# Masked softmax attention pooling over variable-length sequences with a two-layer scorer

A Trainium2 kernel in raw Bass, and a series of changes to it. Each change is traced through the code, then its result is given.

The kernel pools 2048 sequences in 57 batches of 36: each batch spreads 200 tokens per sequence over 40 partitions of 5 tokens, with 3 sequences across 120 partitions and 12 groups along the free dimension. SyncE loads a ring of six `tokens` buffers and stores results, VectorE transposes tokens and scores and takes maxima, TensorE runs both layers and the weighted sums, ScalarE runs tanh, exp and the final scaling, and GpSimd adds the masks. The four compute engines run the same step number n on differently lagged batches, with nine peeled steps, a hardware loop in strides of six, and, GpSimd aside, peeled closing steps. Double-buffered SBUF tensors and PSUM banks are guarded by one semaphore per stage, whose count is, for most stages, the number of batches that have passed that stage. Waits named `after` protect a buffer from being rewritten before its reader has finished.

## The reference

~~~python
import numpy as np
import jax
import jax.numpy as jnp
def _softmax(x, axis=-1):
    return jax.nn.softmax(x, axis=axis)
def _gelu(x):
    return jax.nn.gelu(x, approximate=True)
def _silu(x):
    return jax.nn.silu(x)
def _sigmoid(x):
    return jax.nn.sigmoid(x)
def _layernorm(x, axis=-1, eps=1e-05):
    m = jnp.mean(x, axis=axis, keepdims=True)
    v = jnp.var(x, axis=axis, keepdims=True)
    return (x - m) / jnp.sqrt(v + eps)
def _scatter_add(tgt, idx, src, axis=0):
    return tgt.at[idx].add(src)
def _segment_sum(src, seg, n):
    return jax.ops.segment_sum(src, seg, n)
kernel_name = 'mk_rec_standalone_d1_rec_r8_37c588'
def setup_inputs(seed: int=0):
    np.random.seed(seed)
    _w = jnp.asarray
    def _rec_inputs():
        import jax
        import jax.numpy as jnp
        _rk = jax.random.key(seed)
        r_behavior_embs = -0.000161372 + 0.999968 * jax.random.normal(jax.random.fold_in(_rk, 1), (2048, 200, 64), jnp.float32)
        r_pratical_seq_len = jax.random.randint(jax.random.fold_in(_rk, 2), (2048,), 1, 201, jnp.int32)
        return (r_behavior_embs, r_pratical_seq_len)
    r_behavior_embs, r_pratical_seq_len = _rec_inputs()
    def _L0_rec_setup():
        import jax, jax.numpy as jnp
        import numpy as np
        N, L, D, A, K = (1024, 200, 64, 5, 4)
        key = jax.random.key(seed)
        k1, k2, k3, k4, k5, k6 = jax.random.split(key, 6)
        return {'behavior_embs': jax.random.normal(k1, (N, L, D), dtype=jnp.float32), 'pratical_seq_len': jax.random.randint(k2, (N,), 1, L + 1), 'W1_w': jax.random.normal(k3, (A, D), dtype=jnp.float32) * (1.0 / np.sqrt(D)), 'W1_b': jax.random.normal(k4, (A,), dtype=jnp.float32) * 0.01, 'W2_w': jax.random.normal(k5, (K, A), dtype=jnp.float32) * (1.0 / np.sqrt(A)), 'W2_b': jax.random.normal(k6, (K,), dtype=jnp.float32) * 0.01}
    _L0_rec_all = _L0_rec_setup()
    _L0_rec_in = {k: v for k, v in _L0_rec_all.items() if k in ('W1_w', 'W1_b', 'W2_w', 'W2_b')}
    del _L0_rec_all
    return {'r_behavior_embs': r_behavior_embs, 'r_pratical_seq_len': r_pratical_seq_len, 'L0_rec_W1_w': _L0_rec_in['W1_w'], 'L0_rec_W1_b': _L0_rec_in['W1_b'], 'L0_rec_W2_w': _L0_rec_in['W2_w'], 'L0_rec_W2_b': _L0_rec_in['W2_b']}
def reference(r_behavior_embs, r_pratical_seq_len, L0_rec_W1_w, L0_rec_W1_b, L0_rec_W2_w, L0_rec_W2_b):
    import jax
    import jax.numpy as jnp
    def _L0_rec_ref(behavior_embs, pratical_seq_len, W1_w, W1_b, W2_w, W2_b):
        import jax, jax.numpy as jnp
        import numpy as np
        N, L, D, A, K = (1024, 200, 64, 5, 4)
        n, l, d = behavior_embs.shape
        valid = jnp.arange(l) < pratical_seq_len[:, None]
        h = behavior_embs
        s = jnp.tanh(jnp.einsum('nld,ad->nla', h, W1_w) + W1_b)
        s = jnp.einsum('nla,ka->nlk', s, W2_w) + W2_b
        s = jnp.where(valid[:, :, None], s, -jnp.inf)
        s = jnp.swapaxes(s, -1, -2)
        e = jnp.exp(s - jnp.max(s))
        denom = jnp.sum(e, axis=-1, keepdims=True)
        p = e / jnp.where(denom == 0, 1.0, denom)
        return jnp.einsum('nkl,nld->nkd', p, h)
    y = _L0_rec_ref(r_behavior_embs, r_pratical_seq_len, L0_rec_W1_w, L0_rec_W1_b, L0_rec_W2_w, L0_rec_W2_b)
    return y
_drawn_inputs = setup_inputs
def setup_inputs(seed=0):
    import zlib
    import numpy as np
    out = dict(_drawn_inputs(seed))
    spreads = {}
    factors = {'L0_rec_W1_b': 8.0, 'L0_rec_W2_b': 8.0}
    for name, (base, spread) in spreads.items():
        noise = np.random.default_rng([zlib.crc32(name.encode()), seed]).standard_normal(out[name].shape)
        drawn = base * np.exp(spread * noise) if base else spread * noise
        out[name] = jnp.asarray(drawn.astype(out[name].dtype))
    for name, factor in factors.items():
        out[name] = (out[name] * factor).astype(out[name].dtype)
    return out
~~~

## The kernel

This version passes the check below.

~~~python
import concourse.bass as bass
from concourse import mybir
from contextlib import ExitStack
F32 = mybir.dt.float32
I32 = mybir.dt.int32
ALU = mybir.AluOpType
ACT = mybir.ActivationFunctionType
AX = mybir.AxisListType
N, L, D = 2048, 200, 64
A, K = 5, 4
P = 128
Q = 32
NQ = P // Q
SPAN = 40
T = L // SPAN
I = P // SPAN
PU = SPAN * I
G = 12
SLOTS = G * T
BS = G * I
NB = -(-N // BS)
LAST = N - BS
AGAIN = NB * BS - N
J = NQ
NJ = SLOTS // J
PAIRS = G // 2
SINGLES = G - 2 * NQ
ROWS = I * K
HB = D // Q
SH = 8
RING = 6
HALF = RING // 2
STORES = 16 * G
POOL_STORES = (3, 4)
LAG = 3
PEELED = LAG + RING
BIG = 1e30
EARLY = 6
assert SINGLES == NQ and SLOTS % J == 0 and (NB - PEELED) % RING == 0 and LAST >= 0 and D == 2 * Q
C_SAMPLE = 0
C_ONES = C_SAMPLE + I + 1
C_SEL = C_ONES + 2 * ROWS
C_W1 = C_SEL + 2 * 2 * T * K
C_W2 = C_W1 + NQ
C_TOKEN = C_W2 + 2 * NQ * J * 2
C_START = C_TOKEN + T
C_EYE = C_START + 1
C_ALL = C_EYE + P
R_HIDDEN = 0
R_HOLDS = R_HIDDEN + P
R_ALL = R_HOLDS + I * P
def shape_constants(np):
    c = np.zeros((P, C_ALL), np.float32)
    few = np.zeros((A, R_ALL), np.float32)
    p = np.arange(P)
    used = p < PU
    for i in range(I):
        here = used & (p // SPAN == i)
        c[:, C_SAMPLE + i] = np.where(here, 0.0, -BIG)
        few[0, R_HOLDS + i * P:R_HOLDS + (i + 1) * P] = here
        for g in range(2):
            c[:, C_ONES + g * ROWS + i * K:C_ONES + g * ROWS + (i + 1) * K] = here[:, None]
    for q in range(NQ):
        c[Q * q:Q * q + Q, C_W1 + q] = 1
    row, tile = p % Q, p // Q
    for g in range(2):
        for k in range(K):
            paired = (row < 2 * ROWS) & (row // ROWS == g) & (row % K == k)
            single = (row < ROWS) & (tile % 2 == g) & (row % K == k)
            for t in range(T):
                c[:, C_SEL + (t * 2 + g) * K + k] = paired
                c[:, C_SEL + ((T + t) * 2 + g) * K + k] = single
    for h in range(2):
        for q in range(NQ):
            for j in range(J):
                rows = slice(Q * j + A * q, Q * j + A * q + A)
                c[rows, C_W2 + (h * NQ + q) * 2 * J + (j // 2) * 4 + h * 2 + j % 2] = 1
    c[:, C_TOKEN:C_TOKEN + T] = np.arange(T) + 0.5
    c[:, C_START] = np.where(used, -T * (p % SPAN), 0)
    c[:, C_EYE:C_EYE + P] = np.eye(P)
    rows = p[row < NQ * A]
    few[rows % Q % A, R_HIDDEN + rows] = 1
    return c, few
def attention_pooling(nc, h, seq_len, w1, b1, w2, b2, consts, few_consts, zeros, out):
    out_rows = out.rearrange("n k d -> (n k) d")
    def batch_of(first):
        return h[bass.ds(first, BS)].rearrange("(g i) (r t) d -> (i r) g (t d)", i=I, t=T)
    with ExitStack() as ctx:
        def sb(name, shape, dt=F32):
            return ctx.enter_context(nc.sbuf_tensor(name, shape, dt))
        def ps(name, width):
            return ctx.enter_context(nc.psum_tensor(name, [P, 512], F32))
        def sem(name):
            return ctx.enter_context(nc.semaphore(name))
        tokens = [sb(f"tokens{r}", [P, SLOTS * D]) for r in range(RING)]
        tokens_t = [sb(f"tokens_t{x}", [P, SLOTS * D]) for x in range(2)]
        hidden = [sb(f"hidden{x}", [P, NJ * Q]) for x in range(2)]
        scores = [sb(f"scores{x}", [P, J * 2 * SH * K]) for x in range(2)]
        missing = sb("missing", [P, SLOTS])
        token_mask = [sb(f"token_mask{x}", [P, SLOTS]) for x in range(2)]
        biased = sb("biased", [P, SLOTS * K])
        masked = [sb(f"masked{x}", [P, SLOTS * K + 1]) for x in range(2)]
        row_max = [sb(f"row_max{x}", [P, 1]) for x in range(2)]
        top = [sb(f"top{x}", [P, 1]) for x in range(2)]
        exp_bias = [sb(f"exp_bias{x}", [P, I + 1]) for x in range(2)]
        weights = [sb(f"weights{x}", [P, SLOTS * ROWS]) for x in range(2)]
        weights_plain = [sb(f"weights_plain{x}", [P, SLOTS * K]) for x in range(2)]
        all_sums = sb("all_sums", [P, 2 * 2 * T * K])
        own_sums = sb("own_sums", [P, 2 * 2 * T * K])
        denom = sb("denom", [P, 2])
        denom_safe = sb("denom_safe", [P, 2])
        inverse = [sb(f"inverse{x}", [P, 2]) for x in range(2)]
        pooled = [sb(f"pooled{x}", [P, HALF, 3 * D]) for x in range(2)]
        lengths = sb("lengths", [1, N], I32)
        lengths_f = sb("lengths_f", [1, N])
        left = sb("left", [P, (NB + 1) * G])
        const = sb("const", [P, C_ALL])
        few_const = sb("few_const", [A, R_ALL])
        w1_rows = sb("w1_rows", [A, D])
        w2_b1_turned = sb("w2_b1_turned", [A, K + 1])
        w1_stat = sb("w1_stat", [P, HB * NQ * A])
        w2_stat = sb("w2_stat", [P, 2 * P])
        b1_rows = sb("b1_rows", [P, 1])
        b2_all = sb("b2_all", [P, K])
        layer1 = [ps(f"layer1_{x}", 512) for x in range(2)]
        layer2 = [ps(f"layer2_{x}", 512) for x in range(2)]
        sums = [ps(f"sums{x}", 512) for x in range(2)]
        denoms = [ps(f"denoms{x}", 512) for x in range(2)]
        loaded = [sem(f"loaded{r}") for r in range(RING)]
        loaded_first = [sem(f"loaded_first{j}") for j in range(J)]
        stored = [sem(f"stored{x}") for x in range(2)]
        last_stored = sem("last_stored")
        last_stored_pool = sem("last_stored_pool")
        small_loaded = sem("small_loaded")
        lengths_loaded = sem("lengths_loaded")
        b2_loaded = sem("b2_loaded")
        cleared = sem("cleared")
        zeros_loaded = sem("zeros_loaded")
        sides_cleared = sem("sides_cleared")
        left_ready = sem("left_ready")
        lengths_ready = sem("lengths_ready")
        lengths_spread = sem("lengths_spread")
        weights_spread = sem("weights_spread")
        stationary_ready = sem("stationary_ready")
        transposed = sem("transposed")
        layer1_done = sem("layer1_done")
        hidden_ready = sem("hidden_ready")
        layer2_done = sem("layer2_done")
        scores_ready = sem("scores_ready")
        missing_ready = sem("missing_ready")
        mask_ready = sem("mask_ready")
        biased_ready = sem("biased_ready")
        masked_ready = sem("masked_ready")
        row_max_ready = sem("row_max_ready")
        max_spread = sem("max_spread")
        top_ready = sem("top_ready")
        exp_bias_ready = sem("exp_bias_ready")
        weights_ready = sem("weights_ready")
        denoms_done = sem("denoms_done")
        sums_done = sem("sums_done")
        all_sums_ready = sem("all_sums_ready")
        own_sums_ready = sem("own_sums_ready")
        denom_ready = sem("denom_ready")
        denom_safe_ready = sem("denom_safe_ready")
        inverse_ready = sem("inverse_ready")
        pooled_ready = sem("pooled_ready")
        CLEARS = 2 * 2 + 2 + 1
        SMALL = 5 * 16
        whole = (NB - 1) * G
        rest = (whole - EARLY * G) // 2
        left_parts = [[(0, EARLY * G, 0)],
                      [(EARLY * G, rest, EARLY * BS)],
                      [(EARLY * G + rest, rest, EARLY * BS + rest * I), (whole, G, LAST)]]
        ind_rows = const[:, C_ONES:C_ONES + 2 * ROWS]
        stationary1 = w1_stat[:, :].rearrange("p (b m) -> p b m", b=HB)
        stationary2 = w2_stat[:, :].rearrange("p (h m) -> p h m", h=2)
        def after(eng, s, count):
            if not isinstance(count, int) or count > 0:
                eng.wait_ge(s, count)
        def steps(eng, work, end, peeled_end=0):
            loop_end = NB - peeled_end
            for n in range(PEELED):
                work(n, n % RING, n // RING)
            with eng.Fori(0, (loop_end - PEELED) // RING) as i:
                for u in range(PEELED, PEELED + RING):
                    work(i * RING + u, u % RING, i + u // RING)
            for n in range(loop_end, end):
                work(n, n % RING, n // RING)
        def store(eng, half, slot, n, first, signal, groups=range(G), skipped=0):
            dst = out_rows[bass.ds(first * K, n * BS * K)].rearrange("(s g r) d -> g r s d", s=n, g=G)
            for g in groups:
                c, row, col = (g // 2, g % 2 * ROWS, g % 2 * D) if g < 2 * NQ else (g - 2 * NQ, 0, 2 * D)
                skip = max(skipped - g * I, 0) * K
                if skip < ROWS:
                    src = pooled[half][Q * c + row + skip:Q * c + row + ROWS, slot:slot + n, col:col + D]
                    eng.dma_start(dst[g, skip:ROWS], src).then_inc(signal, 16)
        block = ctx.enter_context(nc.Block())
        @block.sync
        def _(sp):
            def load(r, first):
                sp.dma_start(tokens[r][0:PU, :].rearrange("p (g n) -> p g n", g=G),
                             batch_of(first)).then_inc(loaded[r], 16)
            def load_part(j):
                g = G // J
                sp.dma_start(tokens[0][0:PU, j * NJ * D:(j + 1) * NJ * D].rearrange("p (g n) -> p g n", g=g),
                             batch_of(0)[:, j * g:(j + 1) * g, :]).then_inc(loaded_first[j], 16)
            load_part(0)
            load_part(1)
            sp.dma_start(const[:, :], consts).then_inc(small_loaded, 16)
            sp.dma_start(few_const[:, :], few_consts).then_inc(small_loaded, 16)
            load_part(2)
            load_part(3)
            for b in range(1, RING):
                sp.wait_ge(sides_cleared, b)
                load(b, b * BS)
            with sp.Fori(0, NB // RING - 1) as i:
                for u in range(RING):
                    sp.wait_ge(sums_done, i * RING + (u + 1))
                    load(u, (i * RING + (RING + u)) * BS)
                    if u % HALF == HALF - 1:
                        sp.wait_ge(pooled_ready, i * RING + (u + 1))
                        store(sp, u // HALF, 0, HALF, (i * RING + (u - HALF + 1)) * BS, stored[u // HALF])
            for b in range(NB // RING * RING, NB):
                sp.wait_ge(sums_done, b - RING + 1)
                load(b % RING, min(b * BS, LAST))
            for b in range(NB // RING * RING - RING + HALF - 1, NB - 1, HALF):
                sp.wait_ge(pooled_ready, b + 1)
                store(sp, b % RING // HALF, 0, HALF, (b - HALF + 1) * BS, stored[b % RING // HALF])
            sp.wait_ge(pooled_ready, NB - 1)
            store(sp, 0, 0, HALF - 1, (NB - HALF) * BS, last_stored, groups=range(G - POOL_STORES[0]))
            sp.wait_ge(pooled_ready, NB)
            store(sp, 0, HALF - 1, 1, LAST, last_stored, groups=range(G - POOL_STORES[1]), skipped=AGAIN)
            sp.wait_ge(stored[0], STORES * (NB // RING))
            sp.wait_ge(stored[1], STORES * (NB // RING))
            sp.wait_ge(last_stored, 16 * (2 * G - sum(POOL_STORES) - AGAIN // I))
        @block.gpsimd
        def _(pool):
            edge = P - Q
            for r in range(1, RING):
                nc.gpsimd.memset(tokens[r][edge:P, :], 0.0).then_inc(sides_cleared, 1)
            pool.wait_ge(sides_cleared, RING - 1)
            pool.wait_ge(cleared, CLEARS)
            pool.wait_ge(b2_loaded, 16)
            pool.wait_ge(small_loaded, SMALL)
            def count_missing(b):
                nc.gpsimd.tensor_tensor(
                    missing[:, :].rearrange("p (c t g) -> p c t g", c=PAIRS, t=T),
                    left[:, bass.ds(b * G, G)].rearrange("p (c g) -> p c g", g=2).unsqueeze(2).to_broadcast(
                        [P, PAIRS, T, 2]),
                    const[:, C_TOKEN:C_TOKEN + T].unsqueeze(1).unsqueeze(3).to_broadcast([P, PAIRS, T, 2]),
                    ALU.subtract).then_inc(missing_ready, 1)
            def make_mask(x):
                nc.gpsimd.tensor_scalar(token_mask[x][:, :], missing[:, :], 0.0, 2 * BIG,
                                        ALU.min, ALU.mult).then_inc(mask_ready, 1)
            def select_sums(b):
                pool.wait_ge(all_sums_ready, b + 1)
                after(pool, denom_ready, b)
                nc.gpsimd.tensor_tensor(own_sums[:, :], all_sums[:, :], const[:, C_SEL:C_SEL + 4 * T * K],
                                        ALU.mult).then_inc(own_sums_ready, 1)
            def mask_scores(b, r, turn):
                x = r % 2
                pool.wait_ge(scores_ready, b + 1)
                nc.gpsimd.tensor_tensor(
                    biased[:, :].rearrange("p (h s k) -> p h s k", h=J // 2, k=K),
                    scores[x][:, :].rearrange("p (h s k) -> p h s k", h=J // 2, k=K)[:, :, 0:2 * NJ, :],
                    b2_all[:, :].unsqueeze(1).unsqueeze(1).to_broadcast([P, J // 2, 2 * NJ, K]), ALU.add
                ).then_inc(biased_ready, 1)
                pool.wait_ge(biased_ready, b + 1)
                pool.wait_ge(mask_ready, b + 1)
                after(pool, weights_ready, b - 1)
                nc.gpsimd.tensor_tensor(
                    masked[x][:, 0:SLOTS * K].rearrange("p (s k) -> p s k", k=K),
                    biased[:, :].rearrange("p (s k) -> p s k", k=K),
                    token_mask[x][:, :].unsqueeze(2).to_broadcast([P, SLOTS, K]), ALU.add
                ).then_inc(masked_ready, 1)
                if isinstance(b, int) and b + 1 == EARLY:
                    pool.wait_ge(left_ready, 3)
                count_missing(b + 1)
                pool.wait_ge(missing_ready, b + 2)
                after(pool, masked_ready, b)
                if not isinstance(b, int) or b >= 1:
                    select_sums(b - 1)
                make_mask(1 - x)
                pool.wait_ge(top_ready, b + 1)
                nc.gpsimd.tensor_tensor(exp_bias[x][:, :], const[:, C_SAMPLE:C_SAMPLE + I + 1],
                                        top[x][:, 0:1].to_broadcast([P, I + 1]),
                                        ALU.subtract).then_inc(exp_bias_ready, 1)
            pool.wait_ge(left_ready, 1)
            count_missing(0)
            pool.wait_ge(missing_ready, 1)
            make_mask(0)
            steps(pool, mask_scores, NB)
            select_sums(NB - 1)
            pool.wait_ge(pooled_ready, NB - 1)
            store(pool, 0, 0, HALF - 1, (NB - HALF) * BS, last_stored_pool, groups=range(G - POOL_STORES[0], G))
            pool.wait_ge(pooled_ready, NB)
            store(pool, 0, HALF - 1, 1, LAST, last_stored_pool, groups=range(G - POOL_STORES[1], G))
            pool.wait_ge(last_stored_pool, 16 * sum(POOL_STORES))
        @block.vector
        def _(dve):
            for banks, width in ((layer1, NJ * Q), (denoms, 4 * T * K)):
                for bank in banks:
                    nc.vector.memset(bank[:, 0:width], 0.0).then_inc(cleared, 1)
            for x in range(2):
                nc.vector.memset(masked[x][:, SLOTS * K:], -BIG / 10).then_inc(cleared, 1)
            nc.vector.memset(left[:, NB * G:], 0.0).then_inc(cleared, 1)
            dve.wait_ge(cleared, CLEARS)
            dve.wait_ge(lengths_loaded, 16)
            nc.vector.tensor_copy(lengths_f[:, :], lengths[:, :]).then_inc(lengths_ready, 1)
            def place_weights():
                dve.wait_ge(small_loaded, SMALL)
                dve.wait_ge(weights_spread, 1)
                nc.vector.tensor_copy(b1_rows[:, :], layer1[1][:, HB * A + K:HB * A + K + 1]).then_inc(stationary_ready, 1)
                nc.vector.tensor_tensor(
                    w1_stat[:, :].rearrange("p (b q a) -> p b q a", b=HB, q=NQ),
                    layer1[1][:, 0:HB * A].rearrange("p (b a) -> p b a", b=HB).unsqueeze(2).to_broadcast([P, HB, NQ, A]),
                    const[:, C_W1:C_W1 + NQ].unsqueeze(1).unsqueeze(3).to_broadcast([P, HB, NQ, A]),
                    ALU.mult).then_inc(stationary_ready, 1)
                places = 2 * NQ * J * 2
                nc.vector.tensor_tensor(
                    w2_stat[:, :].rearrange("p (m k) -> p m k", k=K),
                    layer1[1][:, HB * A:HB * A + K].unsqueeze(1).to_broadcast([P, places, K]),
                    const[:, C_W2:C_W2 + places].unsqueeze(2).to_broadcast([P, places, K]),
                    ALU.mult).then_inc(stationary_ready, 1)
            def transpose_tokens(r, first, end):
                cols = slice(first * NJ * D, end * NJ * D)
                nc.vector.transpose(tokens_t[r % 2][:, cols], tokens[r][:, cols]).then_inc(transposed, 1)
            def invert(m, y):
                dve.wait_ge(denom_safe_ready, m + 1)
                after(dve, pooled_ready, m - 1)
                nc.vector.reciprocal(inverse[y][:, :], denom_safe[:, :]).then_inc(inverse_ready, 1)
            def step(n, r, turn):
                x, y = r % 2, (r + 1) % 2
                steady = not isinstance(n, int)
                tokens_here = steady or n < NB
                scores_here = steady or 2 <= n < NB + 2
                denoms_here = steady or 3 <= n
                if scores_here:
                    dve.wait_ge(layer2_done, n - 1)
                    after(dve, masked_ready, n - 3)
                    nc.vector.transpose(
                        scores[x][:, :].rearrange("p (m s k) -> p s m k", m=J, s=SH),
                        layer2[x][:, 0:SH * Q].rearrange("p (s m k) -> p s m k", s=SH, m=J)).then_inc(scores_ready, 1)
                if steady or 4 <= n <= NB:
                    invert(n - 4, x)
                if tokens_here:
                    if steady or n:
                        dve.wait_ge(loaded[r], turn * 16 if r == 0 else turn * 16 + 16)
                    else:
                        dve.wait_ge(zeros_loaded, 16)
                        dve.wait_ge(loaded_first[0], 16)
                        dve.wait_ge(loaded_first[1], 16)
                    after(dve, layer1_done, n - 1)
                    transpose_tokens(r, 0, 2)
                    if not steady and n == 0:
                        place_weights()
                if scores_here:
                    dve.wait_ge(masked_ready, n - 1)
                    nc.vector.reduce_max(row_max[x][:, :], masked[x][:, :], AX.X).then_inc(row_max_ready, 1)
                if tokens_here:
                    if not steady and n == 0:
                        dve.wait_ge(loaded_first[2], 16)
                    transpose_tokens(r, 2, 3)
                if scores_here:
                    dve.wait_ge(max_spread, n - 1)
                    nc.vector.reduce_max(top[x][:, :], layer2[x][:, SH * Q:SH * Q + P], AX.X).then_inc(top_ready, 1)
                if denoms_here:
                    dve.wait_ge(own_sums_ready, n - 2)
                    nc.vector.reduce_sum(denom[:, :], own_sums[:, :].rearrange("p (r s) -> p r s", r=2),
                                         AX.X).then_inc(denom_ready, 1)
                if tokens_here:
                    if not steady and n == 0:
                        dve.wait_ge(loaded_first[3], 16)
                    transpose_tokens(r, 3, 4)
                if denoms_here:
                    dve.wait_ge(denom_ready, n - 2)
                    after(dve, inverse_ready, n - 3)
                    nc.vector.scalar_tensor_tensor(denom_safe[:, :], denom[:, :], 0.0, denom[:, :],
                                                   ALU.is_equal, ALU.add).then_inc(denom_safe_ready, 1)
                if not steady and n >= NB:
                    invert(n - 3, y)
            steps(dve, step, NB + LAG)
        @block.tensor
        def _(pe):
            def spread_lengths(part, bank):
                at = left_parts[part][0][0]
                for col, n, first in left_parts[part]:
                    for i in range(I):
                        last = nc.tensor.matmul(bank[:, col - at:col - at + n],
                                                few_const[0:1, R_HOLDS + i * P:R_HOLDS + (i + 1) * P],
                                                lengths_f[0:1, first + i:first + i + I * (n - 1) + 1:I],
                                                start=(i == 0), stop=(i == I - 1))
                last.then_inc(lengths_spread, 1)
            def first_layer(n, x):
                after(pe, hidden_ready, n - 1)
                for j in range(J):
                    half = tokens_t[x][:, j // 2 * 2 * NJ * D:(j // 2 + 1) * 2 * NJ * D].rearrange(
                        "p (c g t b r) -> p g b c t r", g=2, t=T, b=HB, r=Q)
                    if j % 2 == 0:
                        pe.wait_ge(transposed, n * 3 + (1 if j == 0 else 3))
                    for b in range(HB):
                        last = nc.tensor.matmul(layer1[x][Q * j:Q * j + NQ * A, 0:NJ * Q], stationary1[:, b, :],
                                                half[:, j % 2, b], start=(b == 0), stop=(b == HB - 1),
                                                tile_position=(0, Q * j))
                last.then_inc(layer1_done, 1)
            def denominators(b, x):
                pe.wait_ge(weights_ready, b + 1)
                after(pe, all_sums_ready, b - 1)
                plain = weights_plain[x][:, :].rearrange("p (c s) -> p c s", c=PAIRS)
                for c in range(NQ):
                    single = NQ + c // 2
                    last = nc.tensor.matmul(denoms[x][Q * c:Q * c + 2 * ROWS, 0:4 * T * K], ind_rows,
                                            plain[:, c:single + 1:single - c, :],
                                            start=True, stop=True, tile_position=(0, Q * c))
                last.then_inc(denoms_done, 1)
            def sums_of_pairs(b, r, x, slots):
                if 0 in slots:
                    after(pe, pooled_ready, b - 1)
                buf = tokens[r][:, :].rearrange("p (c g t d) -> p c g t d", c=PAIRS, g=2, t=T)
                w = weights[x][:, :].rearrange("p (c t m) -> p c t m", c=PAIRS, t=T)
                for t in slots:
                    for c in range(NQ):
                        nc.tensor.matmul(sums[x][Q * c:Q * c + 2 * ROWS, 0:2 * D], w[:, c, t, :], buf[:, c, :, t, :],
                                         start=(t == 0), stop=(t == T - 1), tile_position=(0, Q * c))
            def sums_of_singles(r, x):
                buf = tokens[r][:, :].rearrange("p (c g t d) -> p c g t d", c=PAIRS, g=2, t=T)
                w = weights[x][:, :].rearrange("p (c t m) -> p c t m", c=PAIRS, t=T)
                for t in range(T):
                    for c in range(NQ):
                        pair, g = NQ + c // 2, c % 2
                        last = nc.tensor.matmul(sums[x][Q * c:Q * c + ROWS, 2 * D:3 * D],
                                                w[:, pair, t, g * ROWS:(g + 1) * ROWS], buf[:, pair, g, t, :],
                                                start=(t == 0), stop=(t == T - 1), tile_position=(0, Q * c))
                last.then_inc(sums_done, 1)
            def spread_max(b, x):
                pe.wait_ge(row_max_ready, b + 1)
                nc.tensor.transpose(layer2[x][:, SH * Q:SH * Q + P], row_max[x][:, 0:1].to_broadcast([P, P]),
                                    const[:, C_EYE:C_EYE + P]).then_inc(max_spread, 1)
            def second_layer(n, x):
                pe.wait_ge(hidden_ready, n + 1)
                after(pe, top_ready, n - 1)
                for half, n_slots in ((0, SH), (1, NJ - SH)):
                    last = nc.tensor.matmul(layer2[x][:, 0:n_slots * Q], stationary2[:, half, :],
                                            hidden[x][:, half * SH * Q:(half * SH + n_slots) * Q],
                                            start=(half == 0), stop=(half == 1))
                last.then_inc(layer2_done, 1)
            def step(n, r, turn):
                x = r % 2
                steady = not isinstance(n, int)
                layers = steady or n < NB
                summed = steady or n >= 2
                last_layers = not steady and n == NB - 1
                ahead = T if steady or n < NB - 1 else 3 if last_layers else 2
                if layers:
                    first_layer(n, x)
                if not steady and n == 0:
                    spread_lengths(1, sums[0])
                    spread_lengths(2, sums[1])
                    pe.wait_ge(left_ready, 1)
                if not steady and n == 2:
                    pe.wait_ge(left_ready, 3)
                if summed:
                    denominators(n - 2, x)
                    sums_of_pairs(n - 2, (r - 2) % RING, x, range(ahead))
                if steady or 1 <= n < NB + 1:
                    spread_max(n - 1, 1 - x)
                if last_layers:
                    second_layer(n, x)
                if summed:
                    if ahead < T:
                        sums_of_pairs(n - 2, (r - 2) % RING, x, range(ahead, T))
                    sums_of_singles((r - 2) % RING, x)
                if layers and not last_layers:
                    second_layer(n, x)
            pe.wait_ge(cleared, CLEARS)
            pe.wait_ge(small_loaded, SMALL)
            for b in range(HB):
                for q in range(NQ):
                    nc.tensor.matmul(layer1[1][Q * q:Q * q + Q, b * A:(b + 1) * A], w1_rows[:, b * Q:(b + 1) * Q],
                                     const[0:A, C_EYE:C_EYE + A], start=True, stop=True, tile_position=(0, Q * q))
            nc.tensor.matmul(layer1[1][:, HB * A:HB * A + K + 1], few_const[:, R_HIDDEN:R_HIDDEN + P],
                             w2_b1_turned[:, :], start=True, stop=True).then_inc(weights_spread, 1)
            pe.wait_ge(lengths_ready, 1)
            spread_lengths(0, layer2[0])
            pe.wait_ge(stationary_ready, 3)
            steps(pe, step, NB + 2, peeled_end=RING)
        @block.scalar
        def _(act):
            act.dma_start(lengths[:, :], seq_len.unsqueeze(0)).then_inc(lengths_loaded, 16)
            act.dma_start(tokens[0][PU:P, :], zeros).then_inc(zeros_loaded, 16)
            act.dma_start(w1_rows[:, :], w1).then_inc(small_loaded, 16)
            with nc.allow_non_contiguous_dma(reason="a few weights"):
                act.dma_start(w2_b1_turned[:, 0:K], w2.rearrange("k a -> a k")).then_inc(small_loaded, 16)
                act.dma_start(w2_b1_turned[:, K:], b1.unsqueeze(1)).then_inc(small_loaded, 16)
            act.dma_start(b2_all[:, :], b2.unsqueeze(0).to_broadcast([P, K])).then_inc(b2_loaded, 16)
            def keep_left(part, bank):
                at = left_parts[part][0][0]
                end = left_parts[part][-1][0] + left_parts[part][-1][1]
                act.wait_ge(lengths_spread, part + 1)
                nc.scalar.activation(left[:, at:end], bank[:, 0:end - at],
                                     ACT.Identity, bias=const[:, C_START:C_START + 1]).then_inc(left_ready, 1)
            act.wait_ge(small_loaded, SMALL)
            keep_left(0, layer2[0])
            act.wait_ge(stationary_ready, 3)
            def step(n, r, turn):
                x, y = r % 2, (r + 1) % 2
                if not isinstance(n, int) or 1 <= n < NB + 1:
                    act.wait_ge(layer1_done, n)
                    after(act, layer2_done, n - 2)
                    nc.scalar.activation(hidden[y][:, :], layer1[y][:, 0:NJ * Q], ACT.Tanh,
                                         bias=b1_rows[:, 0:1]).then_inc(hidden_ready, 1)
                if isinstance(n, int) and n == 1:
                    keep_left(1, sums[0])
                    keep_left(2, sums[1])
                if not isinstance(n, int) or 3 <= n:
                    act.wait_ge(denoms_done, n - 2)
                    after(act, own_sums_ready, n - 3)
                    nc.scalar.copy(all_sums[:, :], denoms[y][:, 0:4 * T * K]).then_inc(all_sums_ready, 1)
                if not isinstance(n, int) or 2 <= n < NB + 2:
                    act.wait_ge(exp_bias_ready, n - 1)
                    after(act, sums_done, n - 3)
                    source = masked[x][:, 0:SLOTS * K].rearrange("p (s k) -> p s k", k=K)
                    for i in range(I):
                        nc.scalar.activation(
                            weights[x][:, :].rearrange("p (s i k) -> p s i k", i=I, k=K)[:, :, i, :],
                            source, ACT.Exp, bias=exp_bias[x][:, i:i + 1])
                    nc.scalar.activation(weights_plain[x][:, :], masked[x][:, 0:SLOTS * K], ACT.Exp,
                                         bias=exp_bias[x][:, I:I + 1]).then_inc(weights_ready, 1)
                if not isinstance(n, int) or 3 <= n:
                    act.wait_ge(sums_done, n - 2)
                    act.wait_ge(inverse_ready, n - 2)
                    half, slot = (r - LAG) % RING // HALF, (r - LAG) % HALF
                    after(act, stored[half], (turn - (1 if r < LAG else 0)) * STORES)
                    for part, cols in enumerate((slice(0, 2 * D), slice(2 * D, 3 * D))):
                        ins = nc.scalar.activation(pooled[half][:, slot, cols], sums[y][:, cols], ACT.Copy,
                                                   scale=inverse[y][:, part:part + 1])
                    ins.then_inc(pooled_ready, 1)
            steps(act, step, NB + LAG)
_INS = ["r_behavior_embs", "r_pratical_seq_len", "L0_rec_W1_w", "L0_rec_W1_b", "L0_rec_W2_w", "L0_rec_W2_b"]
def kernel(**inputs):
    import numpy as _np
    import concourse.bacc as _bacc
    from concourse import mybir as _mybir
    from concourse.bass_utils import run_bass_kernel_spmd as _run
    nc = _bacc.Bacc("TRN2", target_bir_lowering=False, num_devices=1)
    arrays = {f"in_{name}_dram": _np.ascontiguousarray(inputs[name]) for name in _INS}
    arrays["in_consts_dram"], arrays["in_few_consts_dram"] = shape_constants(_np)
    arrays["in_zeros_dram"] = _np.zeros((P - PU, SLOTS * D), _np.float32)
    args = [nc.dram_tensor(name, a.shape, _mybir.dt.from_np(a.dtype), kind="ExternalInput").ap()
            for name, a in arrays.items()]
    args.append(nc.dram_tensor("out_0_dram", (N, K, D), F32, kind="ExternalOutput").ap())
    attention_pooling(nc, *args)
    r = _run(nc, [arrays], core_ids=[0])
    return r.results[0]["out_0_dram"]
~~~

## The check

Each version is built for the chip and then run in the instruction-level simulator with its race detector on. The run must end, and the outputs must be finite and agree with the reference within bounds. A version can fail by a data race (a PSUM bank conflict among them), a semaphore race, a deadlock, NaN or inf, wrong values, a read of memory that it has not written, or a refusal by the build. The simulator fills memory that was never written with NaN and refuses most reads of bytes that still belong to an earlier tile.

## Change 1, to the kernel above

~~~diff
--- before.py
+++ after.py
@@ -107,6 +107,7 @@
         weights_plain = [sb(f"weights_plain{x}", [P, SLOTS * K]) for x in range(2)]
         all_sums = sb("all_sums", [P, 2 * 2 * T * K])
         own_sums = sb("own_sums", [P, 2 * 2 * T * K])
+        added = sb("added", [P, 2 * 2 * T * K])
         denom = sb("denom", [P, 2])
         denom_safe = sb("denom_safe", [P, 2])
         inverse = [sb(f"inverse{x}", [P, 2]) for x in range(2)]
@@ -254,7 +255,7 @@
                                         ALU.min, ALU.mult).then_inc(mask_ready, 1)
             def select_sums(b):
                 pool.wait_ge(all_sums_ready, b + 1)
-                after(pool, denom_ready, b)
+                after(pool, denom_ready, b * 2)
                 nc.gpsimd.tensor_tensor(own_sums[:, :], all_sums[:, :], const[:, C_SEL:C_SEL + 4 * T * K],
                                         ALU.mult).then_inc(own_sums_ready, 1)
             def mask_scores(b, r, turn):
@@ -364,16 +365,12 @@
                 if scores_here:
                     dve.wait_ge(max_spread, n - 1)
                     nc.vector.reduce_max(top[x][:, :], layer2[x][:, SH * Q:SH * Q + P], AX.X).then_inc(top_ready, 1)
-                if denoms_here:
-                    dve.wait_ge(own_sums_ready, n - 2)
-                    nc.vector.reduce_sum(denom[:, :], own_sums[:, :].rearrange("p (r s) -> p r s", r=2),
-                                         AX.X).then_inc(denom_ready, 1)
                 if tokens_here:
                     if not steady and n == 0:
                         dve.wait_ge(loaded_first[3], 16)
                     transpose_tokens(r, 3, 4)
                 if denoms_here:
-                    dve.wait_ge(denom_ready, n - 2)
+                    dve.wait_ge(denom_ready, (n - 2) * 2)
                     after(dve, inverse_ready, n - 3)
                     nc.vector.scalar_tensor_tensor(denom_safe[:, :], denom[:, :], 0.0, denom[:, :],
                                                    ALU.is_equal, ALU.add).then_inc(denom_safe_ready, 1)
@@ -516,6 +513,12 @@
                     act.wait_ge(denoms_done, n - 2)
                     after(act, own_sums_ready, n - 3)
                     nc.scalar.copy(all_sums[:, :], denoms[y][:, 0:4 * T * K]).then_inc(all_sums_ready, 1)
+                    act.wait_ge(own_sums_ready, n - 2)
+                    after(act, denom_safe_ready, n - 3)
+                    for part in range(2):
+                        cols = slice(part * 2 * T * K, (part + 1) * 2 * T * K)
+                        nc.scalar.activation(added[:, cols], own_sums[:, cols], ACT.Copy,
+                                             accum_out=denom[:, part:part + 1]).then_inc(denom_ready, 1)
                 if not isinstance(n, int) or 2 <= n < NB + 2:
                     act.wait_ge(exp_bias_ready, n - 1)
                     after(act, sums_done, n - 3)
~~~

The sum of `own_sums` into `denom` moves from a VectorE `reduce_sum` to two ScalarE Copy activations with `accum_out`, and `denom_ready` now rises by two per batch. Two things are to be checked: whether ScalarE's wait on `own_sums_ready` ahead of the exponentials can always be met by `select_sums`, and whether every wait on `denom_ready` and `denom_safe_ready` orders the accesses to `own_sums` and `denom`.

In step n ScalarE, past its tanh, copies into `all_sums`, raising `all_sums_ready` to n - 2, and then runs `act.wait_ge(own_sums_ready, n - 2)`. That count comes from `select_sums(n - 3)`, inside `mask_scores(n - 2)` or, for step 59, after GpSimd's loop. Ahead of it GpSimd needs `weights_ready` n - 3 and `denom_ready` 2(n - 3), from ScalarE's steps n - 2 and n - 1, and `scores_ready` n - 1. The last is VectorE's step n, behind `layer2_done` n - 1 from TensorE's step n - 2, which used `weights_ready` n - 3 and, from the head of ScalarE's step n - 1, `hidden_ready` n - 1. Nothing in this chain needs the exponentials of step n, so the wait can be met.

GpSimd rewrites `own_sums` for batch b only at `denom_ready` 2b, after both Copies of every earlier batch. ScalarE rewrites `denom` only at `denom_safe_ready` n - 3, raised after VectorE read the previous batch. VectorE had itself waited for `denom_ready` 2(n - 3), so the earlier writes of `added` are finished too. Within a batch the Copies write columns 0:40 and 40:80. VectorE's last wait is 114, twice 57 batches. Every access is ordered.

Verdict: it passes the check.

Result: the version passed the check.

## Change 2, on top of change 1

~~~diff
--- before.py
+++ after.py
@@ -107,7 +107,7 @@
         weights_plain = [sb(f"weights_plain{x}", [P, SLOTS * K]) for x in range(2)]
         all_sums = sb("all_sums", [P, 2 * 2 * T * K])
         own_sums = sb("own_sums", [P, 2 * 2 * T * K])
-        added = sb("added", [P, 2 * 2 * T * K])
+        added = sb("added", [P, 2 * T * K])
         denom = sb("denom", [P, 2])
         denom_safe = sb("denom_safe", [P, 2])
         inverse = [sb(f"inverse{x}", [P, 2]) for x in range(2)]
@@ -516,8 +516,7 @@
                     act.wait_ge(own_sums_ready, n - 2)
                     after(act, denom_safe_ready, n - 3)
                     for part in range(2):
-                        cols = slice(part * 2 * T * K, (part + 1) * 2 * T * K)
-                        nc.scalar.activation(added[:, cols], own_sums[:, cols], ACT.Copy,
+                        nc.scalar.activation(added[:, :], own_sums[:, part * 2 * T * K:(part + 1) * 2 * T * K], ACT.Copy,
                                              accum_out=denom[:, part:part + 1]).then_inc(denom_ready, 1)
                 if not isinstance(n, int) or 2 <= n < NB + 2:
                     act.wait_ge(exp_bias_ready, n - 1)
~~~

The scratch buffer `added` is halved, and both ScalarE Copy activations that sum `own_sums` into `denom` now write their elementwise output to the same columns of it. Two things are to be checked: whether the two writes of `added`, within a batch and between batches, are ordered as the race detector requires, and whether each `accum_out` column of `denom` depends only on its own half of `own_sums`.

`added` is now 40 columns wide, and both trips of `for part in range(2)` write `added[:, :]`. Ahead of the first trip stand `act.wait_ge(own_sums_ready, n - 2)` and `after(act, denom_safe_ready, n - 3)`. The second count is raised by VectorE after it waited for twice as many `denom_ready` increments, so a new batch's first write follows both writes of the batch before.

Between the two trips there is no wait at all. The first Copy ends with `.then_inc(denom_ready, 1)`, yet ScalarE never waits on `denom_ready`. The Trainium skill's page on ScalarE's activation LUTs says that back-to-back ACTIVATEs overlap, so queue order does not mean that the first has finished. At n = 3, the first batch, the second Copy therefore writes 40 columns that the first may still be writing: an unordered write after write on `added`.

The sums themselves are separate: columns 0:40 of `own_sums` go to `denom` column 0 and 40:80 to column 1. No line reads `added`, so a chip would lose nothing; the race detector's rule is what is broken.

Verdict: it fails with a data race.

Result: the version failed with a data race.

~~~text
RaceCondition: Single-core race (core 0)
WRITE(added) without proper synchronization with prior op WRITE(added) which is Activation instruction #18, but this WRITE is only synchronized with Activation instructions through #17.
Prior Instruction I-2450 : ACT Activation wait:S[own_sums_ready]>=1 out=[dt.float32@added_set:[[40, 128], [1, 40]], dt.float32@denom_set:[[2, 128], [1, 1]]] in=[dt.float32@own_sums_set:[[80, 128], [1, 40]], 0, 1, 0] func=ActivationFunctionType.Copy  update:S[denom_ready]++1
Current Instruction I-2451 : ACT Activation out=[dt.float32@added_set:[[40, 128], [1, 40]], dt.float32@denom_set+1:[[2, 128], [1, 1]]] in=[dt.float32@own_sums_set+40:[[80, 128], [1, 40]], 0, 1, 0] func=ActivationFunctionType.Copy  update:S[denom_ready]++1
~~~

## Change 3, to the kernel above

~~~diff
--- before.py
+++ after.py
@@ -449,10 +449,18 @@
                 steady = not isinstance(n, int)
                 layers = steady or n < NB
                 summed = steady or n >= 2
-                last_layers = not steady and n == NB - 1
-                ahead = T if steady or n < NB - 1 else 3 if last_layers else 2
                 if layers:
-                    first_layer(n, x)
+                    after(pe, hidden_ready, n - 1)
+                    for j in range(J):
+                        half = tokens_t[x][:, j // 2 * 2 * NJ * D:(j // 2 + 1) * 2 * NJ * D].rearrange(
+                            "p (c g t b r) -> p g b c t r", g=2, t=T, b=HB, r=Q)
+                        if j % 2 == 0:
+                            pe.wait_ge(transposed, n * 3 + (1 if j == 0 else 3))
+                        for b in range(HB):
+                            rhs = half[:, j % 2, b]
+                            last = nc.tensor.matmul(layer1[x][Q * j:Q * j + NQ * A, 0:NJ * Q], stationary1[:, b, :], rhs,
+                                                    start=(b == 0), stop=(b == HB - 1), tile_position=(0, Q * j))
+                    last.then_inc(layer1_done, 1)
                 if not steady and n == 0:
                     spread_lengths(1, sums[0])
                     spread_lengths(2, sums[1])
@@ -460,18 +468,42 @@
                 if not steady and n == 2:
                     pe.wait_ge(left_ready, 3)
                 if summed:
-                    denominators(n - 2, x)
-                    sums_of_pairs(n - 2, (r - 2) % RING, x, range(ahead))
+                    buf = tokens[(r - 2) % RING][:, :].rearrange("p (c g t d) -> p c g t d", c=PAIRS, g=2, t=T)
+                    w = weights[x][:, :].rearrange("p (c t m) -> p c t m", c=PAIRS, t=T)
+                    plain = weights_plain[x][:, :].rearrange("p (c s) -> p c s", c=PAIRS)
+                    pe.wait_ge(weights_ready, n - 1)
+                    after(pe, all_sums_ready, n - 3)
+                    for c in range(NQ):
+                        single = NQ + c // 2
+                        last = nc.tensor.matmul(denoms[x][Q * c:Q * c + 2 * ROWS, 0:4 * T * K], ind_rows,
+                                                plain[:, c:single + 1:single - c, :],
+                                                start=True, stop=True, tile_position=(0, Q * c))
+                    last.then_inc(denoms_done, 1)
+                    after(pe, pooled_ready, n - 3)
+                    for t in range(T):
+                        for c in range(NQ):
+                            nc.tensor.matmul(sums[x][Q * c:Q * c + 2 * ROWS, 0:2 * D], w[:, c, t, :], buf[:, c, :, t, :],
+                                             start=(t == 0), stop=(t == T - 1), tile_position=(0, Q * c))
                 if steady or 1 <= n < NB + 1:
-                    spread_max(n - 1, 1 - x)
-                if last_layers:
-                    second_layer(n, x)
+                    pe.wait_ge(row_max_ready, n)
+                    nc.tensor.transpose(layer2[1 - x][:, SH * Q:SH * Q + P], row_max[1 - x][:, 0:1].to_broadcast([P, P]),
+                                        const[:, C_EYE:C_EYE + P]).then_inc(max_spread, 1)
                 if summed:
-                    if ahead < T:
-                        sums_of_pairs(n - 2, (r - 2) % RING, x, range(ahead, T))
-                    sums_of_singles((r - 2) % RING, x)
-                if layers and not last_layers:
-                    second_layer(n, x)
+                    for t in range(T):
+                        for c in range(NQ):
+                            pair, g = NQ + c // 2, c % 2
+                            last = nc.tensor.matmul(sums[x][Q * c:Q * c + ROWS, 2 * D:3 * D],
+                                                    w[:, pair, t, g * ROWS:(g + 1) * ROWS], buf[:, pair, g, t, :],
+                                                    start=(t == 0), stop=(t == T - 1), tile_position=(0, Q * c))
+                    last.then_inc(sums_done, 1)
+                if layers:
+                    pe.wait_ge(hidden_ready, n + 1)
+                    after(pe, top_ready, n - 1)
+                    for half, n_slots in ((0, SH), (1, NJ - SH)):
+                        last = nc.tensor.matmul(layer2[x][:, 0:n_slots * Q], stationary2[:, half, :],
+                                                hidden[x][:, half * SH * Q:(half * SH + n_slots) * Q],
+                                                start=(half == 0), stop=(half == 1))
+                    last.then_inc(layer2_done, 1)
             pe.wait_ge(cleared, CLEARS)
             pe.wait_ge(small_loaded, SMALL)
             for b in range(HB):
~~~

TensorE's helper functions are written inline in `step`, and the last steps lose their special order, so all pair sums now precede the max transpose and the second layer always comes last. Two things are to be checked: whether each inlined wait count and buffer index equals what its helper computed, and whether the engines' waits around `layer2_done`, `row_max_ready` and `weights_ready` form no cycle in the last steps.

With b = n - 2, `denominators` waited for `weights_ready` b + 1 and `all_sums_ready` b - 1; the inline code has n - 1 and n - 3. The pairs' `pooled_ready` b - 1 is n - 3. `spread_max(n - 1, 1 - x)` gave `row_max_ready` n on `layer2[1 - x]`, and `second_layer` gave `hidden_ready` n + 1 and `top_ready` n - 1; all are printed so. Buffers remain `tokens[(r - 2) % RING]` and `weights[x]`. Singles still start after all five pair slots, so their `start` clears no open sum.

In step 56 the early matmuls need `weights_ready` 55, from ScalarE's step 56, and `row_max_ready` 56, whose scores rest on `layer2_done` 56 from TensorE's step 55. The second layer then needs `hidden_ready` 57, which follows `layer1_done` 57 at the head of step 56. None of these awaits `layer2_done` 57.

Step 57 needs `weights_ready` 56, resting on `max_spread` 56, and `row_max_ready` 57, resting on `layer2_done` 57: both come from step 56. Step 58 needs `weights_ready` 57, resting on step 57's `max_spread`. Every dependence points backwards, so no cycle closes.

Verdict: it passes the check.

Result: the version passed the check.

## Change 4, on top of change 3

~~~diff
--- before.py
+++ after.py
@@ -107,6 +107,7 @@
         weights_plain = [sb(f"weights_plain{x}", [P, SLOTS * K]) for x in range(2)]
         all_sums = sb("all_sums", [P, 2 * 2 * T * K])
         own_sums = sb("own_sums", [P, 2 * 2 * T * K])
+        added = sb("added", [P, 2 * 2 * T * K])
         denom = sb("denom", [P, 2])
         denom_safe = sb("denom_safe", [P, 2])
         inverse = [sb(f"inverse{x}", [P, 2]) for x in range(2)]
@@ -254,7 +255,7 @@
                                         ALU.min, ALU.mult).then_inc(mask_ready, 1)
             def select_sums(b):
                 pool.wait_ge(all_sums_ready, b + 1)
-                after(pool, denom_ready, b)
+                after(pool, denom_ready, b * 2)
                 nc.gpsimd.tensor_tensor(own_sums[:, :], all_sums[:, :], const[:, C_SEL:C_SEL + 4 * T * K],
                                         ALU.mult).then_inc(own_sums_ready, 1)
             def mask_scores(b, r, turn):
@@ -364,16 +365,12 @@
                 if scores_here:
                     dve.wait_ge(max_spread, n - 1)
                     nc.vector.reduce_max(top[x][:, :], layer2[x][:, SH * Q:SH * Q + P], AX.X).then_inc(top_ready, 1)
-                if denoms_here:
-                    dve.wait_ge(own_sums_ready, n - 2)
-                    nc.vector.reduce_sum(denom[:, :], own_sums[:, :].rearrange("p (r s) -> p r s", r=2),
-                                         AX.X).then_inc(denom_ready, 1)
                 if tokens_here:
                     if not steady and n == 0:
                         dve.wait_ge(loaded_first[3], 16)
                     transpose_tokens(r, 3, 4)
                 if denoms_here:
-                    dve.wait_ge(denom_ready, n - 2)
+                    dve.wait_ge(denom_ready, (n - 2) * 2)
                     after(dve, inverse_ready, n - 3)
                     nc.vector.scalar_tensor_tensor(denom_safe[:, :], denom[:, :], 0.0, denom[:, :],
                                                    ALU.is_equal, ALU.add).then_inc(denom_safe_ready, 1)
@@ -548,6 +545,12 @@
                     act.wait_ge(denoms_done, n - 2)
                     after(act, own_sums_ready, n - 3)
                     nc.scalar.copy(all_sums[:, :], denoms[y][:, 0:4 * T * K]).then_inc(all_sums_ready, 1)
+                    act.wait_ge(own_sums_ready, n - 2)
+                    after(act, denom_safe_ready, n - 3)
+                    for part in range(2):
+                        cols = slice(part * 2 * T * K, (part + 1) * 2 * T * K)
+                        nc.scalar.activation(added[:, cols], own_sums[:, cols], ACT.Copy,
+                                             accum_out=denom[:, part:part + 1]).then_inc(denom_ready, 1)
                 if not isinstance(n, int) or 2 <= n < NB + 2:
                     act.wait_ge(exp_bias_ready, n - 1)
                     after(act, sums_done, n - 3)
~~~

The sum of `own_sums` into `denom` moves from VectorE to two ScalarE Copy activations with `accum_out`, with `denom_ready` counted by two, beside the inlined TensorE steps. Two things are to be checked: whether ScalarE's wait on `own_sums_ready` closes no cycle through `weights_ready` and TensorE's order, and whether the doubled `denom_ready` counts protect `own_sums` and `denom` from being overwritten or read early.

Take ScalarE's step 20. It copies into `all_sums`, raising `all_sums_ready` to 18, then awaits `own_sums_ready` 18, which `select_sums(17)` raises inside `mask_scores(18)`. GpSimd gets there with `weights_ready` 17, raised in ScalarE's step 18, `denom_ready` 34, raised in step 19, and `scores_ready` 19. That last one is VectorE's step 20, after `layer2_done` 19, which closes TensorE's step 18. TensorE's step 18 awaits `weights_ready` 17, `row_max_ready` 18 and `hidden_ready` 19, the last raised at the head of ScalarE's step 19. TensorE awaits `weights_ready` 19, the product of ScalarE's step 20, only in its own step 20. No cycle closes. In step 59 the count 57 comes from the final `select_sums(NB - 1)`.

Each batch adds two to `denom_ready`. `after(pool, denom_ready, b * 2)` holds GpSimd until both Copies of batch b - 1 have read `own_sums`. VectorE's `(n - 2) * 2` admits its read only with both columns written. ScalarE rewrites `denom` and `added` after `denom_safe_ready` n - 3, so VectorE has read the previous batch, having awaited both of its Copies. The two Copies use disjoint columns, 0:40 and 40:80.

Verdict: it passes the check.

Result: the version passed the check.
